# A change to a kernel

A Trainium2 kernel in raw Bass. Each change is traced through the code before it is run; then its result is given, and at the end why.

## The inputs

From the reference program:

~~~python
kernel_name = 'mk_flamingo_gated_d1_seqx_r4_0a0707'
~~~

The reference program's inputs, by name, type and shape:

~~~text
x: float32 [4, 1024, 256]
ctx_768: float32 [4, 154, 192]
mask_BxS2_bk0: bool [4, 154]
g_xattn: float32 [1]
g_ffn: float32 [1]
L0_xattn_W_q: float32 [256, 512]
L0_xattn_W_k: float32 [192, 512]
L0_xattn_W_v: float32 [192, 512]
L0_xattn_W_o: float32 [512, 256]
L0_xattn_b_o: float32 [256]
L0_ffn_gate_w: float32 [32, 256]
L0_ffn_e_bias: float32 [32]
L0_ffn_up_w: float32 [32, 128, 256]
L0_ffn_down_w: float32 [32, 256, 128]
L0_ffn_shared_up_w: float32 [512, 256]
L0_ffn_shared_down_w: float32 [256, 512]
~~~

## The kernel

This version passes the check below. Parts that the changes do not touch are left out, as marked.

~~~python
from contextlib import ExitStack
import concourse.bass as bass
from concourse import mybir
F32 = mybir.dt.float32
BF16 = mybir.dt.bfloat16
I32 = mybir.dt.int32
U32 = mybir.dt.uint32
U8 = mybir.dt.uint8
ALU = mybir.AluOpType
ACT = mybir.ActivationFunctionType
AX_X = mybir.AxisListType.X
P = 128
EPS = 1e-5
BIG = 3.0e38
MASKED = 2.0 ** 100
RSQRT_MAGIC = 1597463007.0
ROUTED_SCALE = 2.5
N_TOK, D = 4096, 256
NB, J = 4, 154
NH, DH, INNER = 8, 64, 512
KC, MC = D // P, INNER // P
NE, NG, GE, TOPG, TOPK = 32, 8, 4, 4, 6
NT = N_TOK // P
TB = 4
NBLK = NT // TB
JP = 160
NCH = NH * JP // P
N_WIN = 8
BANK_H = (3, 2, 3)
BANK_0 = (0, 3, 5)
HALVES = ((0, 4), (1, 5), (2, 6), (3, 7))
REGION = N_TOK + P
N_TILES = 224
N_PAIRS = N_TILES // 2
DUMMY = NE * REGION
WIN = P + J + P
V_SIZE = N_WIN * P
V_AT = NT * D
K_AT = V_AT + NB * V_SIZE
PROB_AT = K_AT + MC * NB * J
Q_AT = PROB_AT + NCH * P
ATT_AT = Q_AT + MC * P
TAIL = NE * 512
RING_BANKS = (0, 1, 2, 3, 4, 5, 7)
FIRST_Q = 11
HEAD_ORDER = ((0, 0), (1, 1), (0, 1), (1, 2), (2, 2), (3, 3), (2, 3), (3, 4), (4, 5), (5, 6), (4, 6), (5, 7), (6, 7),
              (7, 8), (6, 8), (7, 9))
# ... lines 48 to 54 stand in the diff
ROW_0 = DUMMY - TOPK * N_TOK
EARLY, EARLY_PAIRS, XT_EARLY = 8, 8, 6
SEG_END = (EARLY, EARLY, 12, 16, 20, 24, 28, 30, 31, NT)
NSEG = len(SEG_END)
NTAB = -(-NSEG // 4)
C_ALL = C_UP + 4 * NTAB
TABLES = [(4 * a, min(4, NSEG - 4 * a) * NE) for a in range(NTAB)]
DONE = [-(-((TOPK * P * t + NE * (P - 1)) // P) // 2) for t in SEG_END[:-1]]
assert (TOPK * P * EARLY - NE * (P - 1)) // P >= 2 * EARLY_PAIRS
PART_READY = {0: DONE[1], 8: DONE[2], 12: DONE[3], 16: DONE[4], 20: DONE[5], 24: DONE[6]}
PART_LOAD = {DONE[1] + 5 + 12 * t // 5: t for t in range(24)}
PART_LOAD.update({DONE[6] + 5 + 2 * i: 24 + i for i in range(4)})
STORED = sum(p + 13 < N_PAIRS for p in PART_LOAD)
N_EARLY, N_LAST = len(PART_LOAD), NT - SEG_END[6]
ROWS_T, UP, DOWN = 1, 3, 5
LATE = [(i, s) for i in range(FULL, NBLK) for s in range(8) if i >= GAP or s >= 4][:-TB]
SHARED_STEP = {1 + 27 * k // 7: task for k, task in enumerate(LATE)}
def flamingo_block(nc, x, x_t, ctx_t, mask, g_xattn, g_ffn, w_q, w_k, w_v, w_o, b_o, gate_t, e_bias,
                   w_sh, w_moe, consts, out):
    x_tiles = x.rearrange("(t p) d -> p t d", p=P)
    out_tiles = out.rearrange("(t p) d -> t p d", p=P)
    rows = nc.dram_tensor("routed_rows", [DUMMY + NE * P + P, ROW], F32, kind="Internal").ap()
    parts = nc.dram_tensor("token_parts", [TOPK * N_TOK + N_TILES * P, D], F32, kind="Internal").ap()
    part_tiles = parts[0:TOPK * N_TOK, :].rearrange("(t p k) d -> t p (k d)", p=P, k=TOPK)
    with ExitStack() as ctx:
        def sb(name, shape, dt):
            return ctx.enter_context(nc.sbuf_tensor(name, shape, dt))
# ... lines 82 to 84 left out
        x_all = sb("x_all", [P, NT, D], F32)
        big = sb("big", [P, TAIL + 4 * TB * P + TB * ROW + 432], F32)
        xt_in = big[:, 0:V_AT].rearrange("p (t c n) -> p t c n", t=NT, c=KC)
        v_all = [big[:, V_AT + b * V_SIZE:V_AT + (b + 1) * V_SIZE] for b in range(NB)]
# ... lines 89 to 95 left out
        cst = sb("cst", [P, C_ALL], F32)
        ident = cst[:, C_EYE:C_EYE + P]
        iota_e = cst[:, C_IOTA:C_IOTA + NE]
        base_e = cst[:, C_BASE:C_BASE + NE]
        iota_t = cst[:, C_TILE:C_TILE + N_TILES]
        bias_e = sb("bias_e", [P, NE], F32)
        bias_o = sb("bias_o", [P, D], F32)
        gates = sb("gates", [P, 2], F32)
        tanh_g = sb("tanh_g", [P, 2], F32)
        tri_bf = sb("tri_bf", [P, P], BF16)
        ones_bf = sb("ones_bf", [P, P], BF16)
        pad_row = sb("pad_row", [P, ROW], F32)
# ... lines 108 to 110 left out
        nwt = sb("nwt", [P, 3, NT], F32)
        st2 = sb("st2", [P, 6], F32)
        mask_bf = sb("mask_bf", [P, NB, J], BF16)
        mv2 = sb("mv2", [P, 2 * TB, 2], F32)
        rstd2 = sb("rstd2", [P, TB], F32)
        x_n1 = sb("x_n1", [P, 2, D], F32)
        x1t = sb("x1t", [P, KC, P], F32)
        mean_w = x1t[:, 1, :]
        q_t = [big[:, Q_AT:ATT_AT].rearrange("p (m n) -> p m n", m=MC),
               x_n1[:, :, :].rearrange("p a d -> p (a d)").rearrange("p (m n) -> p m n", m=MC)]
        x_n2 = sb("x_n2", [P, 8, ROW], F32)
        mid = sb("mid", [P, 12 * ROW + 2 * 1024], F32)
        ring = mid[:, 0:12 * ROW].rearrange("p (r j d) -> p r j d", r=6, j=2)
        hid = sb("hid", [P, 2, 4, TB * P], F32)
        h_late = hid[:, 1, :, :]
        h_odd = big[:, TAIL:TAIL + 4 * TB * P].rearrange("p (s n) -> p s n", s=4)
        h_shared = [h_late, h_odd] * 3 + [h_late, h_late]
        x_n2b = big[:, TAIL + 4 * TB * P:TAIL + 4 * TB * P + TB * ROW].rearrange("p (t d) -> p t d", t=TB)
        hid_0 = hid[:, 0, :, :].rearrange("p s n -> p (s n)")
        att = sb("att", [P, 3 * NCH * P], F32)
        prob = [att[:, 0:NCH * P], att[:, NCH * P:2 * NCH * P], big[:, PROB_AT:Q_AT]]
# ... lines 132 to 139 stand in the diff
        sums = big[:, 0:N_LAST * TOPK * D].rearrange("p (r k d) -> p r k d", r=N_LAST, k=TOPK)
        parts_sb = [a.rearrange("p (k d) -> p k d", k=TOPK) for a in (
            big[:, TAIL:TAIL + TOPK * D], big[:, TAIL + TOPK * D:TAIL + 2 * TOPK * D],
            x_n2[:, :, :].rearrange("p t d -> p (t d)")[:, 0:TOPK * D])]
        nmax = sb("nmax", [P, 2, NH], F32)
        esum = sb("esum", [P, 2, NH], F32)
        rsum = sb("rsum", [P, 2, NH], F32)
        exp_t = sb("exp_t", [P, P], F32)
        score = sb("score", [P, TB, NE], F32)
        biased = sb("biased", [P, TB, NE], F32)
        mx = sb("mx", [P, TB, 16], F32)
        mn = sb("mn", [P, TB, 16], F32)
        grp = sb("grp", [P, 4, TB, NG], F32)
        best = sb("best", [P, TB, 8], F32)
        group_2 = sb("group_2", [P, TB, 12], F32)
# ... lines 155 to 171 stand in the diff
        run_d = sb("run_d", [P, NE], F32)
        run_h = sb("run_h", [P, NE], F32)
# ... lines 174 to 192 stand in the diff
        skip = sb("skip", [P, NTAB], F32)
        row_i = sb("row_i", [1, N_TILES], I32)
        exp_i = sb("exp_i", [1, N_TILES], I32)
        end_i = sb("end_i", [1, NE], I32)
        flat = hid[:, :, :, :].rearrange("p a s n -> p (a s n)")
        wk, wv, wq, wo = [flat[:, i * 1024:(i + 1) * 1024].rearrange("p (c n) -> p c n", c=n)
                          for i, n in enumerate((2, 2, KC, MC))]
        ctx_w = mid[:, 0:2 * NB * WIN].rearrange("p (c b w) -> p c b w", c=2, b=NB)
        s_x = [sem(f"x_loaded_{i}") for i in range(4)]
        s_xt = [sem(f"x_t_loaded_{i}") for i in range(4)]
        s_wk = sem("key_weights_loaded")
        s_wv = sem("value_weights_loaded")
        s_ctx = [sem(f"context_loaded_{i}") for i in range(2)]
        s_wq = sem("query_weights_loaded")
        s_wo = sem("output_weights_loaded")
        s_wm = sem("query_weights_mean_psum")
        s_wc = sem("query_weights_centred")
        s_const = sem("constants_loaded")
        s_mrow = sem("mask_row_loaded")
        s_sh = sem("shared_weights_loaded")
        s_we = [sem(f"expert_weights_loaded_{i}") for i in range(3)]
# ... lines 214 to 251 left out
        s_sel = sem("selection_ready")
        s_rk = sem("rank_psum")
        s_rkr = sem("rank_taken")
        s_slot = sem("slots_ready")
# ... lines 256 to 270 left out
        s_pick = sem("row_weights_ready")
# ... lines 272 to 279 left out
        def normed_blk(b):
            return norm_sets[b % 3 if b < NBLK - 1 else 3]
        def normed(t):
            return normed_blk(t // TB)[:, t % TB, :]
        def xt(p):
            return xt_early[p % 2] if p < XT_EARLY else xt_late[:, p % 2, :]
        block = ctx.enter_context(nc.Block())
        def map_groups():
            for b in range(0, NB, 2):
# ... lines 289 to 297 left out
        def _(sp):
# ... lines 299 to 312 left out
            sp.dma_start(rows[DUMMY:DUMMY + NE * P, :].rearrange("(t p) d -> p t d", p=P),
                         pad_row[:].unsqueeze(1).broadcast_to([P, NE, ROW])).then_inc(s_zf, 16)
# ... lines 315 to 321 left out
            regs = [[sp.alloc_register(f"sp_row_{i}_{j}") for j in range(4)] for i in range(4)]
            for q in range(NE // 4):
                sp.load(regs[q % 4], end_i[0:1, 4 * q:4 * q + 4])
                for j in range(4):
                    at = sp.snap(regs[q % 4][j], min_val=0, max_val=DUMMY)
                    sp.dma_start(rows[bass.ds(at, P), :], pad_row[:]).then_inc(s_zf, 16)
# ... lines 328 to 331 left out
            def load_rows(p):
                if p % 2 == 0:
                    sp.load(regs[p // 2 % 4], row_i[0:1, 2 * p:2 * p + 4])
                if p >= 6:
                    sp.wait_ge(s_step, ROWS_T + p - 6)
                    sp.wait_ge(s_pick, (p - 6) // 2 + 1)
                for j in range(2):
                    at = sp.snap(regs[p // 2 % 4][p % 2 * 2 + j], min_val=0, max_val=DUMMY + NE * P)
                    sp.dma_start(ring[:, p % 6, j, :], rows[bass.ds(at, P), :]).then_inc(s_ld[p % 6], 16)
# ... lines 341 to 363 left out
        def _(pool):
            for c in range(2):
                nc.gpsimd.memset(ctx_w[:, c, :, 0:P], 0.0)
                nc.gpsimd.memset(ctx_w[:, c, :, P + J:WIN], 0.0)
            for r in range(3):
                nc.gpsimd.memset(prob[r].rearrange("p (h j) -> p h j", h=NH)[:, :, J:JP], 0.0)
            nc.gpsimd.memset(pad_row[:], 0.0)
            for r in range(3):
                nc.gpsimd.memset(norm_sets[r][:, :, R_BASE:ROW], 0.0)
# ... lines 373 to 375 left out
            nc.gpsimd.memset(mean_w, 1.0 / D)
# ... lines 377 to 383 left out
            def normalise(T):
                pool.wait_ge(s_rs, T + 1)
                p3 = prob[T % 3].rearrange("p (h j) -> p h j", h=NH)[:, :, 0:J]
                nc.gpsimd.tensor_tensor(p3, p3, rsum[:, T % 2, :].unsqueeze(2).broadcast_to([P, NH, J]),
                                        ALU.mult).then_inc(s_pn, 1)
# ... lines 389 to 396 left out
            def scatter(i):
                t, k = i // TOPK, i % TOPK
                if t % TB == 0 and k == 0:
                    pool.wait_ge(s_slot, t // TB + 1)
                nc.gpsimd.indirect_dma_start(
                    rows, bass.IndirectOffsetOnAxis(ap=slots[:, t, k:k + 1], axis=0), normed(t), None
# ... lines 403 to 418 left out
            for p in range(N_PAIRS):
                pool.wait_ge(s_ey[p % 2], p // 2 + 1)
                pool.wait_ge(s_step, min(DOWN + p + 1, N_PAIRS + 4))
                for j in range(2):
                    nc.gpsimd.indirect_dma_start(
                        parts, bass.IndirectOffsetOnAxis(ap=place[:, p // 2 % 8, p % 2 * 2 + j:p % 2 * 2 + j + 1], axis=0),
                        y_sb[p % 8][:, j * D:(j + 1) * D], None,
                        bounds_check=bound, oob_is_err=False).then_inc(s_ys[p % 8], 16)
        @block.scalar
        def _(act):
            A = nc.scalar
            for b in range(0, NB, 2):
                for c in range(2):
                    act.dma_start(ctx_w[:, c, b:b + 2, P:P + J],
                                  ctx_t[:, c, b * J:(b + 2) * J].rearrange("p (b j) -> p b j", b=2)).then_inc(s_ctx[b // 2], 16)
            act.dma_start(gates[:, 0:1], g_xattn.partition_broadcast(P)).then_inc(s_const, 16)
            act.dma_start(gates[:, 1:2], g_ffn.partition_broadcast(P)).then_inc(s_const, 16)
            act.dma_start(cst[:], consts).then_inc(s_const, 16)
# ... lines 437 to 439 left out
            act.dma_start(mask_u8, mask.rearrange("b j -> (b j)").partition_broadcast(P)).then_inc(s_mrow, 16)
            act.wait_ge(s_const, 16 * 6)
            A.activation(tanh_g[:], gates[:], ACT.Tanh).then_inc(s_tanh, 1)
# ... lines 443 to 446 left out
            for g, (kind, b, n) in enumerate(groups):
# ... lines 448 to 453 left out
                if g == 8:
                    act.wait_ge(s_wo, 16)
                    A.activation(wo, wo, ACT.Copy, scale=tanh_g[:, 0:1]).then_inc(s_wos, 1)
                if kind == "k":
                    A.activation(k_all[:, n, 2 * b * J:2 * (b + 1) * J], ps[:, bank, 0:2 * J], ACT.Copy,
                                 scale=DH ** -0.5).then_inc(s_ma, 1)
                else:
                    A.activation(v_all[b][:, 512 * n:512 * n + 512], ps[:, bank, :], ACT.Copy).then_inc(s_ma, 1)
            def exps(T, q):
# ... lines 463 to 466 left out
                for i in range(BANK_H[q]):
                    h = BANK_0[q] + i
                    ins = A.activation(prob[T % 3][:, h * JP:h * JP + J], ps[:, q, i * J:(i + 1) * J], ACT.Exp,
                                       bias=nmax[:, T % 2, h:h + 1], scale=rstd1[:, T:T + 1], accum_out=esum[:, T % 2, h:h + 1])
                ins.then_inc(s_exp, 1)
            def normalise(T):
                act.wait_ge(s_rs, T + 1)
                for h in range(NH):
                    p1 = prob[T % 3][:, h * JP:h * JP + J]
                    ins = A.activation(p1, p1, ACT.Copy, scale=rsum[:, T % 2, h:h + 1])
# ... lines 477 to 509 left out
            def logits_exp(b):
# ... lines 511 to 513 left out
                A.activation(exp_t[:], ps[:, 5, 0:P], ACT.Exp, scale=-1.0).then_inc(s_le, 1)
# ... lines 515 to 548 left out
                if p == XT_EARLY:
                    act.wait_ge(s_sca[1], 16 * 24 * 3)
                A.activation(xt(p), ps[:, p % 2, :], ACT.Copy).then_inc(s_xts, 1)
            regs = [[act.alloc_register(f"act_exp_{i}_{j}") for j in range(4)] for i in range(2)]
            def copy_up(p):
                if p == 0:
                    act.wait_ge(s_row, 1)
                    for i in range(3):
                        act.wait_ge(s_we[i], 16)
                if p % 2 == 0:
                    act.load(regs[p // 2 % 2], exp_i[0:1, 2 * p:2 * p + 4])
                for j in range(2):
                    e = act.snap(regs[p // 2 % 2][p % 2 * 2 + j], min_val=0, max_val=NE - 1)
                    ins = A.activation(w_up[p % 2][:, j, :], w_exp[:, bass.ds(e, 1), 0:256].rearrange("p a n -> p (a n)"), ACT.Copy)
                ins.then_inc(s_ewu, 1)
            def save_out(p):
                act.wait_ge(s_step, DOWN + p)
                act.wait_ge(s_pick, p // 2 + 1)
                if p == 6:
                    act.wait_ge(s_sca[1], 16 * 24 * 2)
                if p >= 8:
# ... lines 570 to 576 stand in the diff
                    for i in range(8):
                        act.wait_ge(s_ys[i], 32 * -(-(PART_READY[t] - i) // 8))
                if t == 0:
                    act.wait_ge(s_dn2, 4)
                if t >= 3:
                    act.wait_ge(s_fin, t - 2)
                act.dma_start(parts_sb[t % 3].rearrange("p k d -> p (k d)"), part_tiles[t]).then_inc(s_pl[t % 3], 16)
            for p in range(2):
                save_rows_t(p)
                copy_up(p)
            for p in range(N_PAIRS + 2):
                if p + 2 < N_PAIRS:
                    save_rows_t(p + 2)
                    copy_up(p + 2)
                if p >= 2 and p % 2 == 0:
                    save_out(p - 2)
                if p in SHARED_STEP and SHARED_STEP[p][1] < 4:
                    hidden_late(*SHARED_STEP[p])
                if p in PART_LOAD:
                    load_parts(PART_LOAD[p])
            for t in range(NT - N_LAST, NT):
# ... lines 598 to 600 left out
        def _(dve):
            V = nc.vector
            def newton(var, y, a, half, tmp):
                V.tensor_scalar(a, var, EPS, None, ALU.add)
                V.tensor_scalar(half, var, EPS, -0.5, ALU.add, ALU.mult)
                dve.drain()
                V.tensor_scalar(tmp.bitcast(I32), a.bitcast(I32), 1, None, ALU.logical_shift_right)
                dve.drain()
                V.tensor_scalar(y.bitcast(I32), tmp.bitcast(I32), -1.0, RSQRT_MAGIC, ALU.mult, ALU.add)
                dve.drain()
                for _ in range(3):
                    V.tensor_tensor(a, y, y, ALU.mult)
                    dve.drain()
                    V.tensor_tensor(a, a, half, ALU.mult)
                    dve.drain()
                    V.scalar_tensor_tensor(y, a, 1.5, y, ALU.add, ALU.mult)
                    dve.drain()
# ... lines 618 to 620 left out
            V.tensor_scalar(mask_bf[:].rearrange("p b j -> p (b j)"), mask_u8, -1.0, MASKED / DH, ALU.add, ALU.mult).then_inc(s_mask, 1)
            V.tensor_copy(tri_bf[:], cst[:, C_TRI:C_TRI + P])
            V.tensor_scalar(bias_o[:], bias_o[:], tanh_g[:, 0:1], None, ALU.mult)
            dve.wait_ge(s_clr, 1)
            V.memset(pad_row[:, R_BASE:R_BASE + 1], 1.0).then_inc(s_ready, 1)
# ... lines 626 to 633 left out
            def norm_in_scale(a, b):
                dve.drain()
                n = slice(a, b)
                newton(mv1[:, n, 1], rstd1[:, n], nwt[:, 0, n], nwt[:, 1, n], nwt[:, 2, n])
            for g, (kind, b, n) in enumerate(groups):
# ... lines 639 to 642 left out
                if kind == "k":
                    V.tensor_scalar(k_all[:, n, 2 * b * J:2 * (b + 1) * J], ps[:, bank, 0:2 * J], DH ** -0.5, None,
                                    ALU.mult).then_inc(s_mv, 1)
# ... lines 646 to 659 left out
            def maxima(T, q):
                if q == 0:
                    dve.wait_ge(s_sc, T + 1)
                h, n = BANK_0[q], BANK_H[q]
                V.tensor_reduce(nmax[:, T % 2, h:h + n], ps[:, q, 0:n * J].rearrange("p (a j) -> p a j", a=n),
                                op=ALU.max, axis=AX_X, negate=True)
            def scale_maxima(T, a, b):
                dve.drain()
                V.tensor_scalar(nmax[:, T % 2, a:b], nmax[:, T % 2, a:b], rstd1[:, T:T + 1], None, ALU.mult).then_inc(s_max, 1)
            def invert(T):
                dve.wait_ge(s_exp, 3 * T + 3)
                V.reciprocal(rsum[:, T % 2, :], esum[:, T % 2, :]).then_inc(s_rs, 1)
            def normalise(T):
                p3 = prob[T % 3].rearrange("p (h j) -> p h j", h=NH)[:, :, 0:J]
                V.tensor_tensor(p3, p3, rsum[:, T % 2, :].unsqueeze(2).broadcast_to([P, NH, J]), ALU.mult).then_inc(s_pnv, 1)
            def residual(T):
                dve.wait_ge(s_av, T + 1)
                dve.wait_ge(s_xb, T + 1)
                V.tensor_tensor(x_all[:, T, :], ps[:, 7, 0:D], x_all[:, T, :], ALU.add).then_inc(s_x1, 1)
                dve.drain()
                V.bn_stats(st2[:], x_all[:, T, :])
                dve.drain()
                V.bn_aggr(mv2[:, T % (2 * TB), :], st2[:])
# ... lines 683 to 725 stand in the diff
                for i in range(TB):
                    T = TB * b + i
                    V.tensor_scalar(normed(T)[:, 0:D], x_all[:, T, :], mv[:, i, 0:1], rstd2[:, i:i + 1],
                                    ALU.subtract, ALU.mult).then_inc(s_xn2, 1)
            def add_shared(i, h):
                dve.wait_ge(s_dn, 2 * i + h + 1)
                x2 = x_all[:, TB * i + 2 * h:TB * i + 2 * h + 2, :].rearrange("p t d -> p (t d)")
                V.scalar_tensor_tensor(x2, ps[:, 6 + h, :], tanh_g[:, 1:2], x2, ALU.mult, ALU.add).then_inc(s_acc, 1)
            def add_late(t):
                dve.wait_ge(s_dn2, t - TB * FULL + 1)
                V.scalar_tensor_tensor(x_all[:, t, :], ps[:, 5, t % 2 * D:(t % 2 + 1) * D], tanh_g[:, 1:2], x_all[:, t, :],
                                       ALU.mult, ALU.add).then_inc(s_acc2, 1)
            first, other, low, chosen = [grp[:, i, :, :] for i in range(4)]
            def router_groups(b):
                dve.wait_ge(s_lt, b + 1)
                V.tensor_scalar(score[:].rearrange("p t e -> p (t e)"), ps[:, 5, 0:P], 1.0, None, ALU.add)
                dve.drain()
                V.reciprocal(score[:], score[:])
                dve.drain()
                V.tensor_tensor(biased[:], score[:], bias_e[:].unsqueeze(1).broadcast_to([P, TB, NE]), ALU.add)
                dve.drain()
# ... lines 747 to 757 left out
            def router_select(b):
                for i in range(TB):
                    V.max(best[:, i, :], group_2[:, i, :])
                dve.drain()
                V.memset(best[:, :, TOPG:8], -BIG)
                dve.drain()
                for i in range(TB):
                    V.match_replace(group_r[:, i, :], best[:, i, :], group_2[:, i, :], -2.0e38)
                dve.drain()
                V.tensor_tensor(chosen, group_r[:, :, 0:NG], group_2[:, :, 0:NG], ALU.not_equal)
                dve.drain()
                V.tensor_tensor(masked[:, :, 0:NE].rearrange("p t (g e) -> p t g e", g=NG),
                                biased[:].rearrange("p t (g e) -> p t g e", g=NG),
                                chosen.unsqueeze(3).broadcast_to([P, TB, NG, GE]), ALU.mult)
                dve.drain()
                V.tensor_scalar(masked[:, :, 0:NE], masked[:, :, 0:NE], 0.0, None, ALU.add)
                dve.drain()
                for i in range(TB):
                    V.max(best[:, i, :], masked[:, i, :])
                dve.drain()
                V.memset(best[:, :, TOPK:8], -BIG)
                dve.drain()
                for i in range(TB):
                    V.match_replace(masked_r[:, i, :], best[:, i, :], masked[:, i, :], -2.0e38)
# ... lines 782 to 787 stand in the diff
                V.tensor_reduce(run_d[:], sel[:].rearrange("p t e -> p e t"), op=ALU.add, axis=AX_X)
# ... lines 789 to 801 stand in the diff
                    V.tensor_tensor(run[:, seg * NE:(seg + 1) * NE], live, sel[:, 3, :], ALU.subtract)
                if TB * b + 2 in SEG_END:
                    seg = SEG_END.index(TB * b + 2) + 1
                    V.tensor_tensor(run[:, seg * NE:(seg + 1) * NE], live, run_h[:], ALU.subtract)
                if TB * (b + 1) in SEG_END[:-1]:
                    seg = SEG_END.index(TB * (b + 1)) + 1
# ... lines 808 to 835 stand in the diff
                    scale_maxima(T, 0, BANK_0[1])
                    maxima(T, 1)
                    maxima(T, 2)
                    scale_maxima(T, BANK_0[1], NH)
                if T - 1 in DVE_NORM:
                    dve.drain()
                    normalise(T - 1)
                if T < 6:
                    stats(8 + 4 * T)
                    stats(10 + 4 * T)
                if T == 2:
                    norm_in_scale(8, 20)
                if T == 5:
                    norm_in_scale(20, NT)
                if T >= 3:
                    residual(T - 3)
                if T % 4 == 1 and T >= 9:
                    router_slots((T - 9) // 4)
                if T == NT + 2:
                    V.memset(x_n2c[:, :, R_BASE:ROW], 0.0)
                if T % 4 == 2 and T >= 6:
                    norm_out((T - 6) // 4)
                if T % 4 == 3 and T >= 7:
                    router_groups((T - 7) // 4)
                if T % 4 == 0 and T >= 8:
                    router_select((T - 8) // 4)
                if T < NT:
                    invert(T)
            add_shared(0, 0)
            add_shared(0, 1)
            router_groups(7)
# ... lines 867 to 873 stand in the diff
            V.tensor_tensor(tiles_i, ps[:, 4, 0:4 * NTAB], cst[:, C_UP:C_UP + 4 * NTAB], ALU.add)
            dve.drain()
            V.tensor_scalar(tiles_i, tiles_i, 7, None, ALU.logical_shift_right)
            dve.drain()
            V.tensor_copy(tiles_c.rearrange("p s a n -> p (s a n)"), tiles_i)
            dve.drain()
            V.tensor_tensor(tiles_bf[:], tiles_c[:, 0, :, :], tiles_c[:, 1, :, :], ALU.subtract)
            V.tensor_tensor(tiles_f, tiles_c[:, 0, :, :], tiles_c[:, 1, :, :], ALU.subtract).then_inc(s_til, 1)
            V.tensor_scalar(spill, iota_t, float(P), cst[:, C_PAD:C_PAD + 1], ALU.mult, ALU.add)
            dve.drain()
            V.tensor_scalar(tile_key[:], spill, float(ROW_0 + 1 - TOPK * N_TOK), None, ALU.add)
            dve.wait_ge(s_cum, 1)
            V.tensor_copy(cum[:], ps[:, 4, 64:64 + 2 * NTAB:2])
            dve.drain()
            V.tensor_tensor(excl[:], cum[:], tiles_f[:, :, 0], ALU.subtract)
            V.tensor_tensor(skip[:], tiles_c[:, 0, :, 0], cum[:], ALU.subtract)
            dve.drain()
            for a, (_, n) in enumerate(TABLES):
                V.tensor_scalar(skip_m[0:n, a * P:(a + 1) * P], skip[0:n, a:a + 1].broadcast_to([n, P]), float(P),
                                cst[0:n, C_SEG:C_SEG + 1], ALU.mult, ALU.add)
                V.tensor_scalar(inside[0:n, a, 0:N_TILES], cst[0:n, C_TILE:C_TILE + N_TILES], excl[0:n, a:a + 1], None, ALU.is_ge)
            dve.drain()
            for a, (_, n) in enumerate(TABLES):
                V.scalar_tensor_tensor(inside[0:n, a, 0:N_TILES], cst[0:n, C_TILE:C_TILE + N_TILES], cum[0:n, a:a + 1],
                                       inside[0:n, a, 0:N_TILES], ALU.is_lt, ALU.mult).then_inc(s_pst, 1)
            dve.wait_ge(s_tab, 1)
            V.tensor_tensor(tile_key[:], tile_key[:], ps[:, 5, 0:N_TILES], ALU.add)
            V.tensor_copy(exp_i[:], ps[0:1, 5, 256:256 + N_TILES])
            dve.drain()
# ... lines 903 to 909 stand in the diff
                        dve.wait_ge(s_ys[p % 8], 32 * (p // 8 - 1))
                r = ring[:, 2 * q % 6:2 * q % 6 + 2, :, :].rearrange("p a j d -> p (a j) d")
                V.tensor_tensor(is_e[:], r[:, :, R_ID:R_ID + TOPK], tile_key[:, 4 * q:4 * q + 4].unsqueeze(2).broadcast_to([P, 4, TOPK]),
# ... lines 913 to 924 stand in the diff
                V.tensor_scalar(r, h, 0.0, None, ALU.max)
                dve.drain()
                V.scalar_tensor_tensor(h_t[:, p % 2, :], h, 0.0, r, ALU.max, ALU.mult).then_inc(s_eht, 1)
            def save_out(p):
                dve.wait_ge(s_step, DOWN + p)
                if p == 7:
# ... lines 931 to 937 stand in the diff
            def add_parts(t, step):
                g = parts_sb[t % 3]
                if step == 0:
                    dve.wait_ge(s_pl[t % 3], 16 * (t // 3 + 1))
                    V.tensor_tensor(g[:, 0:3, :], g[:, 0:3, :], g[:, 3:6, :], ALU.add)
                elif step == 1:
                    V.tensor_tensor(g[:, 0, :], g[:, 0, :], g[:, 1, :], ALU.add)
                    V.tensor_tensor(x_all[:, t, :], x_all[:, t, :], g[:, 2, :], ALU.add)
                else:
                    V.tensor_tensor(x_all[:, t, :], x_all[:, t, :], g[:, 0, :], ALU.add).then_inc(s_fin, 1)
            for p in range(N_PAIRS + 2):
                if p < N_PAIRS:
                    relu_square(p)
                if p >= 3 and p % 2:
                    save_out(p - 2)
                if p % 2 == 0 and p < N_PAIRS:
                    pick_rows(p // 2)
                if p in SHARED_STEP and SHARED_STEP[p][1] >= 4:
                    add_late(TB * SHARED_STEP[p][0] + SHARED_STEP[p][1] - 4)
                for step in (2, 1, 0):
# ... lines 958 to 968 left out
            for t in range(NT - N_LAST, NT):
# ... lines 970 to 976 left out
                V.tensor_tensor(x_all[:, t, :], ps[:, t % 4, 0:D], x_all[:, t, :], ALU.add).then_inc(s_fin, 1)
        @block.tensor
        def _(pe):
# ... lines 980 to 992 left out
            for g, (kind, b, n) in enumerate(groups):
# ... lines 994 to 996 left out
                if kind == "k":
                    if n == 0:
                        pe.wait_ge(s_ctx[b], 32)
                    for c in range(2):
                        ins = M(ps[:, bank, 0:2 * J], wk[:, c, n * P:(n + 1) * P], ctx_w[:, c, 2 * b:2 * b + 2, P:P + J],
# ... lines 1002 to 1028 left out
            def mask_row(b, q):
                r = slice(0, DH) if q == 0 else slice(DH, 2 * DH)
                return M(ps[:, q, 0:BANK_H[q] * J].rearrange("p (h j) -> p h j", j=J), ones_bf[r, :],
                         mask_bf[r, b:b + 1, :].broadcast_to([DH, BANK_H[q], J]), start=True, stop=False,
                         skip_group_check=True)
            def head(T, m, half):
                b = T // (NT // NB)
                h = HALVES[m][half]
                q = 0 if h < BANK_0[1] else 1 if h < BANK_0[2] else 2
                r = slice(half * DH, (half + 1) * DH)
                at = (h - BANK_0[q]) * J
                return M(ps[:, q, at:at + J], q_t[T % 2][r, m, :], k_all[r, m, b * J:(b + 1) * J], start=False, stop=True,
                         skip_group_check=True)
            def scores(T):
                b = T // (NT // NB)
# ... lines 1044 to 1077 left out
            def heads_out(T):
                b = T // (NT // NB)
                if T >= 1:
                    pe.wait_ge(s_x1, T)
                for i, (h, c) in enumerate(HEAD_ORDER):
# ... lines 1083 to 1085 left out
                    ins = M(ps[h % 2 * DH:(h % 2 + 1) * DH, 7, h // 2 * P:(h // 2 + 1) * P], v_all[b][:, at:at + DH],
                            prob_t[:, c * P:(c + 1) * P], start=c * P <= h * JP, stop=(c + 1) * P >= h * JP + J,
                            skip_group_check=True)
                ins.then_inc(s_hq, 1)
            def attn_out(T):
# ... lines 1091 to 1093 left out
                for m in range(MC):
                    ins = M(ps[:, 7, 0:D], att_t[:, m * P:(m + 1) * P], wo[:, m, :], start=m == 0, stop=m == MC - 1,
# ... lines 1096 to 1120 left out
            def ranks(b):
                pe.wait_ge(s_sel, b + 1)
                if b >= 1:
                    pe.wait_ge(s_slot, b)
                o = ps[:, 5, 0:P].rearrange("p (t e) -> p t e", t=TB)
                M(o, tri_bf[:], sel[:], start=True, stop=False, skip_group_check=True)
                M(o, ones_bf[:], live.unsqueeze(1).broadcast_to([P, TB, NE]), start=False, stop=False, skip_group_check=True)
                for i in range(TB - 1):
                    ins = M(o[:, i + 1:TB, :], ones_bf[:], sel[:, i:i + 1, :].broadcast_to([P, TB - 1 - i, NE]),
# ... lines 1130 to 1144 left out
            def down(i, h):
# ... lines 1146 to 1151 left out
                for t in (2 * h, 2 * h + 1):
                    for s in range(4):
                        ins = M(ps[:, 6 + h, t % 2 * D:(t % 2 + 1) * D], h_shared[i][:, s, t * P:(t + 1) * P], down_sh[:, s, :],
# ... lines 1155 to 1163 left out
            def down_late(t):
# ... lines 1165 to 1169 left out
                for s in range(4):
                    ins = M(ps[:, 5, t % 2 * D:(t % 2 + 1) * D], h[:, s, t % TB * P:(t % TB + 1) * P], down_sh[:, s, :],
# ... lines 1172 to 1219 left out
            pe.wait_ge(s_slot, NBLK)
            for a, (s, n) in enumerate(TABLES):
                for i in range(2):
                    at = 2 * (i * NTAB + a)
# ... lines 1224 to 1228 left out
            for a, (_, n) in enumerate(TABLES):
# ... lines 1230 to 1232 left out
                ins = M(ps[0:n, 4, at:at + 2], cst[0:n, C_CUM:C_CUM + n], tiles_f[0:n, a, :], start=a == 0, stop=True,
# ... lines 1234 to 1237 left out
            for a, (_, n) in enumerate(TABLES):
                pe.wait_ge(s_pst, a + 1)
                M(ps[:, 5, 0:N_TILES], skip_m[0:n, a * P:(a + 1) * P], inside[0:n, a, 0:N_TILES], start=a == 0,
                  stop=a == NTAB - 1, skip_group_check=True)
            for a, (_, n) in enumerate(TABLES):
                ins = M(ps[0:2, 5, 256:256 + N_TILES], cst[0:n, C_EXP:C_EXP + 2], inside[0:n, a, 0:N_TILES], start=a == 0,
                        stop=a == NTAB - 1, skip_group_check=True)
# ... lines 1245 to 1252 left out
            regs = [[pe.alloc_register(f"pe_exp_{i}_{j}") for j in range(4)] for i in range(2)]
# ... lines 1254 to 1262 left out
            def expert(p, j):
                return pe.snap(regs[p // 2 % 2][p % 2 * 2 + j], min_val=0, max_val=NE - 1)
            def expert_up(p):
                pe.wait_ge(s_xts, p + 1)
                pe.wait_ge(s_ewu, p + 1)
                for j in range(2):
                    for c in range(KC):
                        ins = M(ps[:, 2 + p % 2, j * P:(j + 1) * P], w_up[p % 2][:, j, c * P:(c + 1) * P],
# ... lines 1271 to 1273 left out
            def expert_down(p):
                if p % 2 == 0:
                    pe.load(regs[p // 2 % 2], exp_i[0:1, 2 * p:2 * p + 4])
# ... lines 1277 to 1281 left out
                for j in range(2):
                    e = expert(p, j)
                    ins = M(ps[:, 6 + p % 2, j * D:(j + 1) * D], h_t[:, p % 2, j * P:(j + 1) * P],
                            w_exp[:, bass.ds(e, 1), 256:512].rearrange("p a n -> p (a n)"),
# ... lines 1286 to 1305 left out
            for t in range(N_LAST):
                pe.wait_ge(s_pl2[t], 16)
                for k in range(2, TOPK):
                    ins = M(ps[:, t, 0:D], ident, sums[:, t, k, :], start=k == 2, stop=k == TOPK - 1)
# ... lines 1310 to 1312 left out
def kernel(x, ctx_768, mask_BxS2_bk0, g_xattn, g_ffn, L0_xattn_W_q, L0_xattn_W_k, L0_xattn_W_v, L0_xattn_W_o,
# ... lines 1314 to 1333 left out
    sdn = np.asarray(L0_ffn_shared_down_w).reshape(D, 4, P).transpose(2, 1, 0).reshape(P, -1)
# ... lines 1335 to 1346 left out
    consts[NE:2 * NE, C_UP + 2 * NTAB:C_UP + 2 * NTAB + 2] = 0
    consts[:, C_DST:C_UP] = (np.arange(P)[:, None, None] * TOPK + np.arange(TB)[:, None] * P * TOPK + np.arange(TOPK)).reshape(P, -1)
    arrays = {
        "x": x.reshape(-1, D),
        "x_t": x.reshape(NT, P, KC, P).transpose(3, 0, 2, 1),
        "ctx_t": by_rows(np.asarray(ctx_768).transpose(2, 0, 1).reshape(-1, NB * J), 2),
# ... lines 1353 to 1358 left out
        "w_sh": np.concatenate([sup, sdn], axis=1),
        "w_moe": np.concatenate([ups, downs], axis=2),
# ... lines 1361 to 1372 left out
~~~

## The check

Each version is built for the chip and then run in the instruction-level simulator with its race detector on. The run must end, and the outputs must be finite and agree with the reference within bounds. A version can fail by a data race, a semaphore race, a deadlock, NaN or inf, wrong values, a read of memory that it has not written, or a refusal by the build. The simulator fills memory that was never written with NaN and refuses most reads of bytes that still belong to an earlier tile. The race detector takes semaphore waits and drains, with what follows from them, as order. Queue order serves between TensorE's matmuls and transposes, except in the row-tile case below; on another engine it does not order a compute instruction's write after an earlier compute instruction's read, whatever the distance. It also counts as data races, when nothing orders them, two engines on one PSUM bank and 32-partition quadrant, reads included; two matmuls from different row tiles of one tiling mode into one bank and quadrant; and two Pool instructions in which different Q7 cores both read or both write the same 16 partitions, the cores being counted from each operand's start partition. A wait on an engine's compute instruction covers its earlier compute instructions. Most reads of SBUF or PSUM bytes last written under another tensor's name are refused, padding included.

## Change 1, to the kernel above

~~~diff
--- before.py
+++ after.py
@@ -48,7 +48,7 @@
 C_EYE, C_IOTA, C_BASE, C_TRI, C_CUM, C_TILE, C_EXP, C_SEG, C_PAD, C_DST = 0, 128, 160, 192, 320, 448, 672, 673, 674, 675
 C_UP = C_DST + TB * TOPK
 PAUSE = 320
-R_ID, R_W, R_TO, R_BASE, ROW = D, D + TOPK, D + 2 * TOPK, D + 3 * TOPK, D + 3 * TOPK + 2
+R_ID, R_W, R_TO, R_BASE, ROW = D, D + TOPK, D + TOPK + NE, D + 2 * TOPK + NE, D + 2 * TOPK + NE + 2
 GAP, FULL = 5, 3
 DVE_NORM = tuple(t for t in range(10, NT) if t % 4 in (2, 3))
 ACT_NORM = tuple(t for t in range(10, NT) if t % 4 in (0, 1))
@@ -132,8 +132,8 @@
         x_n2c = att[:, 0:TB * ROW].rearrange("p (t d) -> p t d", t=TB)
         prob_t = att[:, 2 * NCH * P:3 * NCH * P]
         xt_late = att[:, 0:1024].rearrange("p (r n) -> p r n", r=2)
-        h_t = att[:, 1616:2128].rearrange("p (r n) -> p r n", r=2)
-        w_up = [att[:, i:i + 512].rearrange("p (j n) -> p j n", j=2) for i in (1104, 2128)]
+        h_t = att[:, 1720:2232].rearrange("p (r n) -> p r n", r=2)
+        w_up = [att[:, i:i + 512].rearrange("p (j n) -> p j n", j=2) for i in (1208, 2232)]
         x2t = [a.rearrange("p (c n) -> p c n", c=KC) for a in (
             hid_0[:, 0:1024], hid_0[:, 1024:2048], mid[:, 0:1024], mid[:, 1024:2048], mid[:, 2048:3072],
             mid[:, 12 * ROW:12 * ROW + 1024], mid[:, 12 * ROW + 1024:12 * ROW + 2048], att[:, 2816:3840])]
@@ -155,17 +155,16 @@
         group_r = sb("group_r", [P, TB, 12], F32)
         masked = sb("masked", [P, TB, NE + 2], F32)
         masked_r = sb("masked_r", [P, TB, NE + 2], F32)
-        hot = sb("hot", [P, TB, TOPK, NE], F32)
-        picked = sb("picked", [P, TB, TOPK, NE], F32)
-        relu = [hot[:, :, :, :].rearrange("p t k e -> p (t k e)")[:, 0:256], x_n1[:, 0, :]]
-        xt_early = [picked[:, :, :, :].rearrange("p t k e -> p (t k e)")[:, 0:512],
-                    hot[:, :, :, :].rearrange("p t k e -> p (t k e)")[:, 256:768]]
+        scratch = [sb(f"scratch_{i}", [P, n], F32) for i, n in enumerate((768, 512))]
+        relu = [scratch[0][:, 0:256], x_n1[:, 0, :]]
+        xt_early = [scratch[1][:, 0:512],
+                    scratch[0][:, 256:768]]
         y_sb = [hid_0[:, i * 512:(i + 1) * 512] for i in range(4)] + [
-            hot[:, :, :, :].rearrange("p t k e -> p (t k e)")[:, 256:768],
-            picked[:, :, :, :].rearrange("p t k e -> p (t k e)")[:, 0:512],
+            scratch[0][:, 256:768],
+            scratch[1][:, 0:512],
             x_n2[:, :, :].rearrange("p t d -> p (t d)")[:, TOPK * D:TOPK * D + 512],
             big[:, TAIL + 2 * TOPK * D:TAIL + 2 * TOPK * D + 512]]
-        mask_u8 = picked[:, :, :, :].rearrange("p t k e -> p (t k e)")[:, 0:NB * J // 4].bitcast(U8)
+        mask_u8 = scratch[1][:, 0:NB * J // 4].bitcast(U8)
         sel = sb("sel", [P, TB, NE], BF16)
         run = sb("run", [P, (NSEG + 1) * NE], BF16)
         live = run[:, NSEG * NE:(NSEG + 1) * NE]
@@ -174,19 +173,19 @@
         total = sb("total", [P, TB], F32)
         key = sb("key", [P, TB, NE], F32)
         slots = sb("slots", [P, NT, TOPK], U32)
-        weight = sb("weight", [P, TB, TOPK], F32)
         tile_key = sb("tile_key", [P, N_TILES], F32)
         to_spill = sb("to_spill", [P, 4], F32)
         is_e = sb("is_e", [P, 4, TOPK], F32)
-        pick = sb("pick", [P, 4, 2, TOPK], F32)
-        pair_w = sb("pair_w", [P, 8, 4, 2], F32)
+        pick = sb("pick", [P, 4, TOPK], F32)
+        picked_to = sb("picked_to", [P, 4], F32)
+        pair_w = sb("pair_w", [P, 8, 4], F32)
         place = sb("place", [P, 8, 4], U32)
         tiles_i = x_n1[:, 0, 0:4 * NTAB].bitcast(I32)
         tiles_f = x_n1[:, 0, 16:16 + 2 * NTAB].rearrange("p (a n) -> p a n", a=NTAB)
         spill = x_n1[:, 1, 0:N_TILES]
         tiles_c = x1t[:, 0, 0:4 * NTAB].rearrange("p (s a n) -> p s a n", s=2, a=NTAB)
         inside = att[:, 1536:1536 + NTAB * 256].rearrange("p (a n) -> p a n", a=NTAB)
-        skip_m = sb("skip_m", [P, NTAB * P], F32)
+        skip_m = scratch[0][:, 0:NTAB * P]
         tiles_bf = sb("tiles_bf", [P, NTAB, 2], BF16)
         cum = sb("cum", [P, NTAB], F32)
         excl = sb("excl", [P, NTAB], F32)
@@ -570,7 +569,7 @@
                     act.wait_ge(s_ys[p % 8], 32 * (p // 8))
                 for j in range(2):
                     ins = A.activation(y_sb[p % 8][:, j * D:(j + 1) * D], ps[:, 6, j * D:(j + 1) * D], ACT.Copy,
-                                       scale=pair_w[:, p // 2 % 8, j, 0:1])
+                                       scale=pair_w[:, p // 2 % 8, j:j + 1])
                 ins.then_inc(s_ey[0], 1)
             def load_parts(t):
                 if t in PART_READY:
@@ -683,43 +682,8 @@
             def norm_out(b):
                 mv, y = mv2[:, b % 2 * TB:(b % 2 + 1) * TB, :], rstd2[:]
                 a, half, tmp = [nwt[:, i, 0:TB] for i in range(3)]
-                r, w = normed_blk(max(b - 1, 0)), weight[:]
-                dve.drain()
-                V.tensor_scalar(a, mv[:, :, 1], EPS, None, ALU.add)
-                V.tensor_scalar(half, mv[:, :, 1], EPS, -0.5, ALU.add, ALU.mult)
-                if b >= 1:
-                    V.tensor_reduce(w, picked[:], op=ALU.add, axis=AX_X)
-                    V.tensor_scalar(r[:, :, R_TO:R_TO + TOPK], cst[:, C_DST:C_DST + TB * TOPK].rearrange("p (t k) -> p t k", t=TB),
-                                    float(TB * (b - 1) * P * TOPK), None, ALU.add)
-                dve.drain()
-                V.tensor_scalar(tmp.bitcast(I32), a.bitcast(I32), 1, None, ALU.logical_shift_right)
-                if b >= 1:
-                    V.tensor_reduce(total[:], w, op=ALU.add, axis=AX_X)
-                dve.drain()
-                V.tensor_scalar(y.bitcast(I32), tmp.bitcast(I32), -1.0, RSQRT_MAGIC, ALU.mult, ALU.add)
-                if b >= 1:
-                    V.tensor_scalar(total[:], total[:], 1e-20, None, ALU.add)
-                dve.drain()
-                V.tensor_tensor(a, y, y, ALU.mult)
-                if b >= 1:
-                    V.reciprocal(total[:], total[:])
-                dve.drain()
-                V.tensor_tensor(a, a, half, ALU.mult)
-                if b >= 1:
-                    V.tensor_scalar(total[:], total[:], tanh_g[:, 1:2], ROUTED_SCALE, ALU.mult, ALU.mult)
-                dve.drain()
-                V.scalar_tensor_tensor(y, a, 1.5, y, ALU.add, ALU.mult)
-                if b >= 1:
-                    V.tensor_tensor(r[:, :, R_W:R_W + TOPK], w, total[:].unsqueeze(2).broadcast_to([P, TB, TOPK]),
-                                    ALU.mult).then_inc(s_slot, 1)
-                dve.drain()
-                for _ in range(2):
-                    V.tensor_tensor(a, y, y, ALU.mult)
-                    dve.drain()
-                    V.tensor_tensor(a, a, half, ALU.mult)
-                    dve.drain()
-                    V.scalar_tensor_tensor(y, a, 1.5, y, ALU.add, ALU.mult)
-                    dve.drain()
+                dve.drain()
+                newton(mv[:, :, 1], y, a, half, tmp)
                 if 3 <= b < NBLK - 1:
                     dve.wait_ge(s_x2p, b - 2)
                     dve.wait_ge(s_sca[b % 3], 16 * 24 * (b // 3))
@@ -782,6 +746,13 @@
                 dve.drain()
                 V.tensor_tensor(sel[:], masked_r[:, :, 0:NE], masked[:, :, 0:NE], ALU.not_equal).then_inc(s_sel, 1)
             def router_slots(b):
+                r = normed_blk(b)
+                w = r[:, :, R_W:R_W + NE]
+                V.tensor_tensor(w, score[:], sel[:], ALU.mult)
+                V.tensor_scalar(r[:, :, R_TO:R_TO + TOPK], cst[:, C_DST:C_DST + TB * TOPK].rearrange("p (t k) -> p t k", t=TB),
+                                float(TB * b * P * TOPK), None, ALU.add)
+                dve.drain()
+                V.tensor_reduce(total[:], w, op=ALU.add, axis=AX_X)
                 dve.wait_ge(s_rk, b + 1)
                 V.tensor_tensor(key[:], ps[:, 5, 0:P].rearrange("p (t e) -> p t e", t=TB),
                                 base_e.unsqueeze(1).broadcast_to([P, TB, NE]), ALU.add).then_inc(s_rkr, 1)
@@ -789,13 +760,16 @@
                 if TB * b + 2 in SEG_END:
                     V.tensor_tensor(run_h[:], sel[:, 2, :], sel[:, 3, :], ALU.add)
                 dve.drain()
+                V.tensor_scalar(total[:], total[:], 1e-20, None, ALU.add)
                 V.tensor_tensor(key[:], key[:], sel[:], ALU.mult)
                 V.tensor_tensor(live, live, run_d[:], ALU.add)
                 dve.drain()
+                V.reciprocal(total[:], total[:])
                 for i in range(TB):
                     V.max(best[:, i, :], key[:, i, :])
                 dve.drain()
-                V.tensor_copy(normed_blk(b)[:, :, R_ID:R_ID + TOPK], best[:, :, 0:TOPK])
+                V.tensor_scalar(total[:], total[:], tanh_g[:, 1:2], ROUTED_SCALE, ALU.mult, ALU.mult)
+                V.tensor_copy(r[:, :, R_ID:R_ID + TOPK], best[:, :, 0:TOPK])
                 V.tensor_scalar(slots[:, TB * b:TB * b + TB, :], best[:, :, 0:TOPK], -1.0, None, ALU.add)
                 if TB * b + 3 in SEG_END:
                     seg = SEG_END.index(TB * b + 3) + 1
@@ -808,28 +782,8 @@
                     V.tensor_copy(run[:, seg * NE:(seg + 1) * NE], live)
                     if TB * (b + 1) == EARLY:
                         V.tensor_copy(run[:, (seg + 1) * NE:(seg + 2) * NE], live)
-                V.tensor_tensor(hot[:], key[:].unsqueeze(2).broadcast_to([P, TB, TOPK, NE]),
-                                best[:, :, 0:TOPK].unsqueeze(3).broadcast_to([P, TB, TOPK, NE]), ALU.is_equal)
-                dve.drain()
-                V.tensor_tensor(picked[:], hot[:], score[:].unsqueeze(2).broadcast_to([P, TB, TOPK, NE]), ALU.mult)
-                dve.drain()
-            def router_weights(b):
-                r = normed_blk(b)
-                w = weight[:]
-                V.tensor_reduce(w, picked[:], op=ALU.add, axis=AX_X)
-                V.tensor_scalar(r[:, :, R_TO:R_TO + TOPK], cst[:, C_DST:C_DST + TB * TOPK].rearrange("p (t k) -> p t k", t=TB),
-                                float(TB * b * P * TOPK), None, ALU.add)
-                dve.drain()
-                V.tensor_reduce(total[:], w, op=ALU.add, axis=AX_X)
-                dve.drain()
-                V.tensor_scalar(total[:], total[:], 1e-20, None, ALU.add)
-                dve.drain()
-                V.reciprocal(total[:], total[:])
-                dve.drain()
-                V.tensor_scalar(total[:], total[:], tanh_g[:, 1:2], ROUTED_SCALE, ALU.mult, ALU.mult)
-                dve.drain()
-                V.tensor_tensor(r[:, :, R_W:R_W + TOPK], w, total[:].unsqueeze(2).broadcast_to([P, TB, TOPK]),
-                                ALU.mult).then_inc(s_slot, 1)
+                dve.drain()
+                V.tensor_tensor(w, w, total[:].unsqueeze(2).broadcast_to([P, TB, NE]), ALU.mult).then_inc(s_slot, 1)
             for T in range(NT + 3):
                 if T < NT:
                     maxima(T, 0)
@@ -867,7 +821,6 @@
             router_select(7)
             add_shared(1, 0)
             router_slots(7)
-            router_weights(7)
             add_shared(1, 1)
             dve.wait_ge(s_cnt, 1)
             V.scalar_tensor_tensor(end_i[:], ps[0:1, 4, 32:32 + NE], -1.0, base_e[0:1, :], ALU.add, ALU.add).then_inc(s_end, 1)
@@ -903,7 +856,9 @@
             V.tensor_scalar(row_i[:], tile_key[0:1, :], -1.0, None, ALU.add).then_inc(s_row, 1)
             add_shared(2, 0)
             add_shared(2, 1)
+            regs = [[dve.alloc_register(f"dve_exp_{i}_{j}") for j in range(4)] for i in range(2)]
             def pick_rows(q):
+                dve.load(regs[q % 2], exp_i[0:1, 4 * q:4 * q + 4])
                 for p in (2 * q, 2 * q + 1):
                     dve.wait_ge(s_ld[p % 6], 32 * (p // 6 + 1))
                     if q >= 8:
@@ -913,12 +868,14 @@
                                 ALU.is_equal)
                 V.tensor_tensor(to_spill[:], r[:, :, R_BASE], spill[:, 4 * q:4 * q + 4], ALU.mult)
                 dve.drain()
-                V.tensor_tensor(pick[:], r[:, :, R_W:R_W + 2 * TOPK].rearrange("p a (c k) -> p a c k", c=2),
-                                is_e[:].unsqueeze(2).broadcast_to([P, 4, 2, TOPK]), ALU.mult)
-                dve.drain()
-                V.tensor_reduce(pair_w[:, q % 8, :, :], pick[:], op=ALU.add, axis=AX_X)
-                dve.drain()
-                V.tensor_tensor(place[:, q % 8, :], pair_w[:, q % 8, :, 1], to_spill[:], ALU.add).then_inc(s_pick, 1)
+                V.tensor_tensor(pick[:], r[:, :, R_TO:R_TO + TOPK], is_e[:], ALU.mult)
+                for j in range(4):
+                    e = dve.snap(regs[q % 2][j], min_val=0, max_val=NE - 1)
+                    V.tensor_copy(pair_w[:, q % 8, j:j + 1], r[:, j, R_W:R_W + NE][:, bass.ds(e, 1)])
+                dve.drain()
+                V.tensor_reduce(picked_to[:], pick[:], op=ALU.add, axis=AX_X)
+                dve.drain()
+                V.tensor_tensor(place[:, q % 8, :], picked_to[:], to_spill[:], ALU.add).then_inc(s_pick, 1)
             def relu_square(p):
                 dve.wait_ge(s_step, UP + p)
                 h, r = ps[:, 2 + p % 2, 0:256], relu[p % 2]
@@ -931,7 +888,7 @@
                     dve.wait_ge(s_sca[2], 16 * 24 * 2)
                 if p >= 8:
                     dve.wait_ge(s_ys[p % 8], 32 * (p // 8))
-                w = pair_w[:, p // 2 % 8, 2:4, 0]
+                w = pair_w[:, p // 2 % 8, 2:4]
                 V.tensor_tensor(y_sb[p % 8].rearrange("p (j d) -> p j d", j=2),
                                 ps[:, 7, :].rearrange("p (j d) -> p j d", j=2),
                                 w.unsqueeze(2).broadcast_to([P, 2, D]), ALU.mult).then_inc(s_ey[1], 1)
~~~

### Trace

1. The hunks in order.
   - Constants: R_W widens from 6 to NE = 32 columns. R_ID=256, R_W=262, R_TO=294, R_BASE=300, ROW=302 (was 276).
   - `att`: `h_t` and `w_up` move by 104 columns.
   - `hot`/`picked` become `scratch` of 768 and 512 columns, holding `relu`, `xt_early`, `y_sb`, `mask_u8`.
   - `weight` goes, `pick` and `pair_w` lose an axis, `picked_to` is new, and `skip_m` becomes `scratch[0][:, 0:384]`.
   - ACT `save_out`: scale is `pair_w[..., j:j+1]`.
   - `norm_out`: the interleaved weight work goes and `newton` is called.
   - `router_slots`: now makes the per-expert weights, and its last instruction increments `s_slot`. `router_weights` and its tail call go.
   - `pick_rows`: DVE loads `exp_i` into registers and copies one weight column per tile.
   - DVE `save_out`: the `w` slice changes.

2. Row layout: is every column written? D 256 + ids 6 + weights 32 + destinations 6 + base 2 = 302. `norm_out` writes 0:256, `router_slots` writes 256:300, and the memsets write 300:302. `pad_row` is memset whole. Nothing is left unwritten.

3. Space and aliases.
   - `big` gains 104 columns, `mid` 312, `x_n2` 208, `pad_row` 26. Removals are 256 + 384 + 24 + 24 + 32, less 4 for `picked_to`. The total shrinks.
   - `att`: `x_n2c` 0:1208, `w_up[0]` 1208:1720, `h_t` 1720:2232, `w_up[1]` 2232:2744, `x2t[7]` 2816:3840. These are disjoint.
   - `inside` is 1536:2304 (NTAB = 3) and overlaps `w_up` and `h_t`. `copy_up(0)` waits `s_row`, which follows `s_tab`.
   - `y_sb[6]`, `x_n2` columns 1536:2048, lies in the second norm set 1208:2416 and keeps its wait on `s_sca[1]`. `y_sb[7]` (TAIL+3072 on) meets `x_n2b` (to TAIL+3256) and keeps `s_sca[2]`.

4. `skip_m` in `scratch[0]`: can `relu[0]` or `xt_early[1]` overwrite it too soon? DVE writes it, and PE reads it in the table matmuls. `relu_square(0)` waits `s_step`, which PE raises later. Row transposes follow those matmuls as well, since `row_i` comes from them. The PE wait covers PE's earlier reads. `mask_u8` is read by DVE long before `scratch[1]` is reused.

5. `pick_rows`: is `exp_i` safe to load on DVE? It is written, then drained, and `row_i` raises `s_row`. ACT waits `s_row` before `copy_up(0)`, `expert_up(0)` waits `s_ewu`, and `relu_square(0)` waits on PE before `pick_rows(0)`. For q=0 the columns are 0:4, for q=28 they are 112:116, for q=55 they are 220:224. They match the ring order (pair, j) and PE's load `2*p:2*p+4` at p=2q. Values are 0 to 31, so the column is at most 293.

6. Values in `pick_rows`: a real row has a weight in column e equal to the score over the sum, scaled by `tanh_g` and `ROUTED_SCALE`, the same number the one-hot selection gave. A pad row has 0 there. `picked_to` takes R_TO times `is_e`, so a pad row goes to the spill place.

7. `pick_rows` order. The copies into `pair_w` are followed by a drain, then the reduction, a drain, and `place` with `s_pick`. ACT and SP wait `s_pick`, which covers the earlier copies. Reuse after eight q: at q=8, p=16 waits `s_ys[0]` for 32, the scatter of pair 0, which itself followed `s_ey`. `to_spill` is rewritten after drains in the intervening `relu_square` calls. ACT reads columns 0:2 for even pairs, DVE reads 2:4 for odd ones. This holds.

8. `norm_out` and `s_slot` counts. `router_slots` runs at T=9,13,...,33 for b=0..6 and once in the tail for b=7, giving eight increments for `pe.wait_ge(s_slot, NBLK)`. The increment now comes before `norm_out(b+1)`, so no waiter is starved. For b = 3 to 6, R_W of block b is written after `norm_out(b)` has waited for the scatter of block b-3; block 7 uses `x_n2c`, which no earlier block's rows use. `newton` does the same three iterations.

9. `total` in `router_slots`: reduce, drain, +1e-20, drain, reciprocal, drain, scale, drain, final multiply. Each link has a drain.

10. The new first instruction is `V.tensor_tensor(w, score[:], sel[:], ALU.mult)`. Who orders it after `V.tensor_tensor(sel[:], masked_r..., ALU.not_equal).then_inc(s_sel, 1)`, the last line of `router_select`, which has no drain after it? In the old code, the first read of `sel` in `router_slots` came after `dve.wait_ge(s_rk, b + 1)`, and PE's `ranks(b)` waits `s_sel` at b+1, so that wait closed it. The new read stands above the wait.

11. First trip: select(0) at T=8, slots(0) at T=9. Between them `scale_maxima(9, ...)` begins with `dve.drain()`. Middle trip b=3: T=20 to T=21, the same. b=6: T=32 to T=33 has no maxima, but `residual(30)` contains two drains before `router_slots(6)`. These trips are ordered.

12. Last trip, b=7, in the tail: `router_select(7)`, `add_shared(1, 0)`, `router_slots(7)`. `add_shared` is `dve.wait_ge(s_dn, 3)` and one `scalar_tensor_tensor`, with no drain. Could the wait on `s_dn` imply `s_sel` at 8? Only if PE issues `ranks(7)` before `down(1, 0)`. PE's tail order is left out, so nothing printed gives that link. The printed part of `down` shows no wait on `s_sel`.

13. Does the DVE queue itself order the read after the write? The Trainium skill on VectorE says that the pipeline flush after an op does not make a same-engine read-after-write safe, and that a semaphore is needed. It also measured that one intervening op removes the staleness, so the values would probably be right on this schedule. The check counts only waits and drains as order on this engine, and the passing code drains before each such dependency shown.

14. Weighing. Layout, values, aliases, register loads and semaphore counts hold. The one open place is `sel` for block 7: a write, then an intervening add, then a read of the same bytes with neither drain nor an established wait between. The first drain inside `router_slots` comes after the read. The forecast is a race report on that pair. What could still save it is the hidden PE order putting `ranks(7)` before `down(1, 0)`.

Verdict before the run: it fails with a data race (chance of passing: 42 in 100).

### Result

The version failed with a data race.

~~~text
RaceCondition: Single-core race (core 0)
READ(sel) without proper synchronization with prior op WRITE(sel) which is DVE instruction #951, but this READ is only synchronized with DVE instructions through #950.
Prior Instruction I-9038 : DVE TensorTensor out=[dt.bfloat16@sel_set:[[128, 128], [1, 128]]] in=[dt.float32@masked_r_set:[[136, 128], [34, 4], [1, 32]], dt.float32@masked_set:[[136, 128], [34, 4], [1, 32]]] op=AluOpType.not_equal  update:S[selection_ready]++1
Current Instruction I-9041 : DVE TensorTensor out=[dt.float32@att_set+262:[[3840, 128], [302, 4], [1, 32]]] in=[dt.float32@score_set:[[128, 128], [1, 128]], dt.bfloat16@sel_set:[[128, 128], [1, 128]]] op=AluOpType.mult 
~~~

## Trying a fix

Steps 10 and 12 found this. Write #951, `I-9038`, is the `not_equal` into `sel` closing `router_select(7)`; `I-9041` is the new multiply into `att_set+262`, R_W of `x_n2c`, block 7's rows. DVE is covered only through #950. A drain opening `router_slots` supplies the order for every block.

~~~diff
--- before.py
+++ after.py
@@ -749,4 +749,5 @@
                 r = normed_blk(b)
                 w = r[:, :, R_W:R_W + NE]
+                dve.drain()
                 V.tensor_tensor(w, score[:], sel[:], ALU.mult)
                 V.tensor_scalar(r[:, :, R_TO:R_TO + TOPK], cst[:, C_DST:C_DST + TB * TOPK].rearrange("p (t k) -> p t k", t=TB),
~~~

The drain stands between the write of `sel` and its first read in all eight calls, so the reported pair is ordered. It changes no semaphore count and no space. The remaining risk is a second fault that the first one hid: the aliases under `scratch`, the wider rows in `att`, or the register-indexed copies in `pick_rows`, all of which run after this point. The trace found those sound, with some waits left out of the print. Chance of passing: 77 in 100.

The patched version passed the check.

The run confirms the cause and the cure for block 7; the patched version was not run on a chip. The forecast's "all of which run after this point" is false: `mask_u8` is read early, and `V.memset(x_n2c[:, :, R_BASE:ROW], 0.0)` precedes `router_slots(7)`. The drain adds order needed only there, since the seven earlier calls already have one. A drain in the tail, before `router_slots(7)`, would also do.

## Why change 1 failed

The rule is the check's: on DVE only waits and drains, with what follows from them, order a read after a write. Before the change, the first `sel` read in `router_slots` stood below `dve.wait_ge(s_rk, b + 1)`; PE's `ranks(b)` waits `s_sel` at b+1, so that wait covered the write.

On a chip, the Trainium skill's VectorE page says that the pipeline flush does not make a same-engine read-after-write safe, but measured that one intervening DVE op removes the staleness. The add stands between here, so likely only the checker objects; this pair was not run on a chip.

The trace in hindsight. The forecast was right, and by the right cause: steps 10 to 12 singled out block 7. Step 13 is false in "the passing code drains before each such dependency shown": there the `sel` pair of block 7 has no drain and is ordered by `dve.wait_ge(s_rk, b + 1)`, as step 10 had said. Steps 12 and 14 left PE's tail order open because its lines are left out; the message settles it, since the `s_dn` wait did not carry `s_sel` at 8. The pass of the patched version fits what steps 2 to 9 closed, though it tests none of those hunks alone.

To carry over. When a change adds a DVE read at the head of a helper, above the wait that used to cover the operand, check each call site, the tail call included, for a drain between the last write and that read, or a wait there that can pass only after that write. Any wait will not do: the one on `s_dn` stood between the two here and gave no order.
